# A change to a kernel

A Trainium2 kernel in Tile. Each change is traced through the code before it is run; then its result is given, and at the end why.

## The inputs

From the reference program:

~~~python
kernel_name = 'mk_recurrent_d1_jaxref_r2_63b9a3'
_drawn_inputs = setup_inputs
def setup_inputs(seed: int=0):
    np.random.seed(seed)
    _w = jnp.asarray
    def _L0_attn_setup():
        import jax, jax.numpy as jnp
        import numpy as np
        import math
        B, L, D, N = (8, 2048, 512, 16)
        key = jax.random.key(seed)
        k1, k2, k3, k4, k5, k6 = jax.random.split(key, 6)
        return {'x': jax.random.normal(k1, (B, L, D), dtype=jnp.float32), 'delta': jax.random.normal(k2, (D, N, 1), dtype=jnp.float32), 'alpha': jax.random.normal(k3, (D, N, 1), dtype=jnp.float32), 'beta': jax.random.normal(k4, (D, N, 1), dtype=jnp.float32), 'gamma': jax.random.normal(k5, (D, N), dtype=jnp.float32), 'omega': jax.random.normal(k6, (D,), dtype=jnp.float32)}
    _L0_attn_in = _L0_attn_setup()
    def _L0_ffn_setup():
        import jax, jax.numpy as jnp
        import numpy as np
        D_MODEL = 512
        NUM_EXPERTS = 8
        TOP_K = 2
        key = jax.random.key(seed)
        ks = jax.random.split(key, 5)
        scale = 1.0 / np.sqrt(D_MODEL)
        x = jax.random.normal(ks[0], (4, 1024, D_MODEL), dtype=jnp.float32)
        We = jax.random.uniform(ks[1], (NUM_EXPERTS, D_MODEL, D_MODEL), jnp.float32, -scale, scale)
        be = jax.random.uniform(ks[2], (NUM_EXPERTS, D_MODEL), jnp.float32, -scale, scale)
        Wg = jax.random.uniform(ks[3], (NUM_EXPERTS, D_MODEL), jnp.float32, -scale, scale)
        bg = jax.random.uniform(ks[4], (NUM_EXPERTS,), jnp.float32, -scale, scale)
        return {'x': x, 'We': We, 'be': be, 'Wg': Wg, 'bg': bg}
    _L0_ffn_in = _L0_ffn_setup()
    _d = {'L0_attn_x': _L0_attn_in['x'], 'L0_attn_delta': _L0_attn_in['delta'], 'L0_attn_alpha': _L0_attn_in['alpha'], 'L0_attn_beta': _L0_attn_in['beta'], 'L0_attn_gamma': _L0_attn_in['gamma'], 'L0_attn_omega': _L0_attn_in['omega'], 'L0_ffn_We': _L0_ffn_in['We'], 'L0_ffn_be': _L0_ffn_in['be'], 'L0_ffn_Wg': _L0_ffn_in['Wg'], 'L0_ffn_bg': _L0_ffn_in['bg']}
    _x0 = _d['L0_attn_x']
    _d['L0_attn_x'] = jax.random.normal(jax.random.fold_in(jax.random.key(seed), 1), (2, 4096, 512), dtype=_x0.dtype)
    del _x0
    return _d
def setup_inputs(seed=0):
    import zlib
    import numpy as np
    out = dict(_drawn_inputs(seed))
    spreads = {}
    factors = {'L0_ffn_be': 4.592}
    for name, (base, spread) in spreads.items():
        noise = np.random.default_rng([zlib.crc32(name.encode()), seed]).standard_normal(out[name].shape)
        drawn = base * np.exp(spread * noise) if base else spread * noise
        out[name] = jnp.asarray(drawn.astype(out[name].dtype))
    for name, factor in factors.items():
        out[name] = (out[name] * factor).astype(out[name].dtype)
    return out
~~~

## The kernel

This version passes the check below. Parts that the changes do not touch are left out, as marked.

~~~python
from contextlib import ExitStack
import concourse.bass as bass
import concourse.tile as tile
from concourse import mybir
from concourse.masks import make_identity
from concourse._compat import with_exitstack
FP = mybir.dt.float32
BF = mybir.dt.bfloat16
U32 = mybir.dt.uint32
I32 = mybir.dt.int32
AF = mybir.ActivationFunctionType
ALU = mybir.AluOpType
AX = mybir.AxisListType
P = 128
EPS = 1e-5
SX = 4
DOUBLED = 2
TO_ACT = (1, 2)
IL = 2
AHEAD = 7
READY = 5
TURNED = 3
TABLES = 8
BEHIND = 2
EARLY = 2
NOWHERE = float(1 << 20)
class InOrder:
    def __init__(self, tc):
        self.tc = tc
        self.last = {}
        self.info = mybir.DependencyInfo(
            mybir.DependencyClass.NoSync, mybir.DependencyReason.SCHED_ONLY
        )
        for name in ("tensor", "vector", "scalar", "gpsimd", "sync"):
            setattr(self, name, InOrderEngine(self, getattr(tc.nc, name)))
    def follow(self, made):
        before = self.last.get(made.ins.engine)
        if before is not None:
            self.tc.add_manual_dep(made.ins, before.name, self.info, reason="in order")
        self.last[made.ins.engine] = made.ins
        return made
class InOrderEngine:
    def __init__(self, order, engine):
        self.order = order
        self.engine = engine
    def __getattr__(self, name):
        make = getattr(self.engine, name)
        return lambda *args, **kwargs: self.order.follow(make(*args, **kwargs))
@with_exitstack
def tile_ssm_then_moe(
# ... lines 51 to 60 left out
    out: bass.AP,
    n_batch: int,
):
    nc = tc.nc
    C, _, D = x_rev.shape
    T = C * P
    NE = w_e.shape[0]
    KD = D // P
    N = params.shape[2] * P // D
    GD = P // N
    G = D // GD
    CB = C // n_batch
    NT = C + NE - 1
    QD = D // 4
    GQ = QD // GD
    NR = 4
    NP = GD // NR
    NS = 4
    TB = 6
    H = P // 2
    NB2 = n_batch // 2
    PSUM = bass.MemoryType.PSUM
    const = ctx.enter_context(tc.tile_pool(name="const", bufs=1))
    dram = ctx.enter_context(tc.tile_pool(name="dram", bufs=1, space=bass.MemoryType.DRAM))
    k_dram = dram.tile([D // IL, 2 * H * IL], FP)
    s_dram = dram.tile([T, D + SX], FP)
    yx_dram = dram.tile([T, 2 * D], FP)
    ident = const.tile([P, P], FP)
    x_idx = [const.tile([P, NT], U32, name=f"x_idx{r}") for r in range(2)]
    o_idx = [const.tile([P, NT], U32, name=f"o_idx{r}") for r in range(2)]
    e_idx = [const.tile([P, NT], I32, name=f"e_idx{r}") for r in range(2)]
    eps = const.tile([P, 1], FP)
    lo = const.tile([P, 2, C], BF)
    hi = const.tile([P, 2, C], BF)
    iota_s = const.tile([P, P], BF)
    token = const.tile([P, C, 2], BF)
    io = InOrder(tc)
    make_identity(io, ident)
    sm = const.tile([P, 6, 12], FP)
    io.gpsimd.memset(eps, EPS)
    big = const.tile([P, 5, QD * C], FP)
    def bc(ap, *shape):
        return ap.to_broadcast(list(shape))
    w_sb = big[:, 1:3, :].rearrange("p i (e k d) -> p (i e) k d", k=KD, d=D)
    be_sb = big[:, 4, 0 : NE * D].rearrange("p (e d) -> p e d", d=D)
    spare = {4: NE * D, 3: 0, 0: 0}
    def buffers(n, region, width):
        at = spare[region]
        spare[region] = at + n * width
        assert spare[region] <= QD * C
        return [big[:, region, at + i * width : at + (i + 1) * width] for i in range(n)]
    FIRST = AHEAD + 1
# ... lines 113 to 120 left out
    def gather(to, of, idx):
        io.gpsimd.indirect_dma_start(
            out=to, out_offset=None, in_=of,
            in_offset=bass.IndirectOffsetOnAxis(ap=idx, axis=0),
        )
    puts = []
    def scatter(to, r, j, of):
        put = io.gpsimd.indirect_dma_start(
            out=to, out_offset=bass.IndirectOffsetOnAxis(ap=o_idx[r][:, j : j + 1], axis=0),
            in_=of, in_offset=None, bounds_check=T - 1, oob_is_err=False,
        )
        for before in puts:
            tc.declare_no_dep(
                put.ins, before.ins, reason="each token has one slot: other rows"
            )
        puts.append(put)
    held_e = {}
    def experts_of(r, j, engine):
        n = 4
        key = (r, j // n, engine)
        if key not in held_e:
            j0 = j // n * n
            j1 = min(j0 + n, NT)
            _, held_e[key] = nc.values_load_multi_w_load_instructions(
                e_idx[r][0:1, j0:j1], engines=[engine], min_val=0, max_val=NE - 1,
                skip_runtime_bounds_check_because="a count of NE - 1 comparisons",
            )
        return held_e[key][j % n]
    work_list = [(r, j) for r in range(2) for j in range(NT)]
    def x_of(i):
        r, j = work_list[i]
        if r == 1 and j < FIRST:
            return x_b[j]
        return yx_b[i % len(yx_b)][:, D : 2 * D]
    def fetch(i):
        r, j = work_list[i]
        if r == 0 or j < FIRST:
            gather(x_of(i), x, x_idx[r][:, j : j + 1])
        if r == 1:
            gather(sg_b[j % len(sg_b)], s_dram[:, :], x_idx[r][:, j : j + 1])
    def fetch_first(i):
        r, j = work_list[i]
        gather(yx_b[i % len(yx_b)], yx_dram[:, :], x_idx[r][:, j : j + 1])
    def mean_of(i):
        m = sm[:, i % 6, :]
        io.vector.bn_stats(m[:, 0:6], x_of(i))
        io.vector.bn_aggr(m[:, 6:8], m[:, 0:6])
        io.scalar.activation(m[:, 8:9], m[:, 7:8], AF.Sqrt, bias=eps)
    def normalise(i):
# ... lines 170 to 183 left out
        )
    def turn(i, pt):
        xn = xn_b[i % len(xn_b)]
        for k in range(KD):
            io.tensor.transpose(pt[:, k, :], xn[:, k * P : (k + 1) * P], ident)
        io.scalar.copy(xnT_b[i % len(xnT_b)], pt.rearrange("p k t -> p (k t)"))
    def expert(i, pe):
        r, j = work_list[i]
        e = experts_of(r, j, mybir.EngineType.PE)
        xnT = xnT_b[i % len(xnT_b)]
        for k in range(KD):
            io.tensor.matmul(
                pe, xnT[:, k * P : (k + 1) * P],
                w_sb[:, bass.ds(e, 1), k, :].rearrange("p e d -> p (e d)"),
                start=k == 0, stop=k == KD - 1,
            )
    def bias_of(i):
        r, j = work_list[i]
        e = experts_of(r, j, mybir.EngineType.DVE)
        return be_sb[:, bass.ds(e, 1), :].rearrange("p e d -> p (e d)")
    def weights_of(i):
        sg = sg_b[work_list[i][1] % len(sg_b)]
        return sg[:, D : D + 1], sg[:, D + 1 : D + 2]
    def end_first(i, pe):
        r, j = work_list[i]
        yx = yx_b[i % len(yx_b)]
        io.vector.tensor_add(yx[:, 0:D], pe, bias_of(i))
        scatter(yx_dram[:, :], r, j, yx)
    def take_first(i):
        w1, w2 = weights_of(i)
        io.scalar.activation(
            y_b[i % len(y_b)], yx_b[i % len(yx_b)][:, 0:D], AF.Copy, scale=w1
        )
    def add_bias(i):
        w1, w2 = weights_of(i)
        y = y_b[i % len(y_b)]
        io.vector.scalar_tensor_tensor(y, bias_of(i), w2, y, ALU.mult, ALU.add)
    def add_expert(i, pe):
        w1, w2 = weights_of(i)
        y = y_b[i % len(y_b)]
        io.vector.scalar_tensor_tensor(y, pe, w2, y, ALU.mult, ALU.add)
        io.scalar.activation(g_b[i % len(g_b)], y, AF.Silu)
    def put_out(i):
        r, j = work_list[i]
        g, o = g_b[i % len(g_b)], o_b[i % len(o_b)]
        io.vector.tensor_mul(g, g, sg_b[j % len(sg_b)][:, 0:D])
        io.vector.tensor_add(o, g, yx_b[i % len(yx_b)][:, D : 2 * D])
        scatter(out, r, j, o)
    tabs, made = {}, []
    BC = 4
    NM = C // BC
    def make(r, b, buffers_of):
        cs = slice(b * BC, (b + 1) * BC)
        at, hot, val = buffers_of(b)
# ... lines 238 to 250 left out
    def put(table):
        r, b, at, val = made.pop(0)
        if b == 0:
            tabs[r] = table.tile([P, 2, NT], FP, tag="rt", name=f"tab{r}")
        for j in range(BC):
            c = b * BC + j
            io.tensor.matmul(
                tabs[r].rearrange("p f j -> p (f j)"), at[:, j, :],
                val[:, j].rearrange("p f j -> p (f j)"), start=c == 0, stop=c == C - 1,
            )
    def table_end(r, ef):
        ts = tabs[r]
        row, none = ef[:, 0, :], ef[:, 1, :]
        io.vector.tensor_copy(none, ts[:, 1, :])
        io.vector.scalar_tensor_tensor(row, ts[:, 0, :], float(H), none, ALU.mult, ALU.add)
        io.vector.tensor_scalar(x_idx[r], row, float(-H), 0.0, ALU.add, ALU.max)
        io.vector.tensor_scalar(none, ts[:, 0, :], 0.0, NOWHERE + H, ALU.is_equal, ALU.mult)
        io.vector.scalar_tensor_tensor(o_idx[r], row, float(-H), none, ALU.add, ALU.add)
    with ExitStack() as ab:
        abc = ab.enter_context(tc.tile_pool(name="ab_const", bufs=1))
        xn = big[:, 0:4, :].rearrange("p i (d c) -> p (i d) c", c=C)
        xs = [big[:, i, :].rearrange("p (d c) -> p d c", c=C) for i in range(4)]
        steps = abc.tile([P, P + 1], FP)
        assert 2 * CB == C and NP * n_batch <= NE
        mask = abc.tile([P, NE, C], BF)
        carry = mask[:, 0 : NP * n_batch]
        lnq = abc.tile([P, G], FP)
        q_half = abc.tile([P, G], FP)
        coef_p = abc.tile([P, G, NP], FP)
        stats = abc.tile([P, C, 4], FP)
        gate_b = abc.tile([P, NE], FP)
        flip = abc.tile([P, P], FP)
        logits = abc.tile([P, C, NE], FP)
        toep_b = abc.tile([P, TB, GD, H], FP)
        came_b = abc.tile([P, NS * NP * 2 * C], FP)
        came = came_b.rearrange("p (i d s c) -> p i d s c", i=NS, d=NP, s=2)
        work = ab.enter_context(tc.tile_pool(name="ab_work", bufs=2))
        ps_w = ab.enter_context(tc.tile_pool(name="ps_w", bufs=1, space=PSUM))
        ps_y = ab.enter_context(tc.tile_pool(name="ps_y", bufs=NR + 2, space=PSUM))
        ps_r = ab.enter_context(tc.tile_pool(name="ps_r", bufs=1, space=PSUM))
        iota_e = abc.tile([P, NE], FP)
        iota_f = abc.tile([P, NT], FP)
        tri = abc.tile([P, P], BF)
        ones = abc.tile([P, P], BF)
        def toep_of(g, half):
            return toep_b[half * H : (half + 1) * H, g % TB].rearrange("p h t -> p (h t)")
        def load_toep(g):
            src = k_dram[g * GD // IL : (g + 1) * GD // IL, 0:H]
            io.sync.dma_start(
                out=toep_of(g, g % 2).rearrange("p (h t) -> p h t", h=GD // IL),
                in_=bass.AP(
                    src.tensor, src.offset, [[IL, H], [2 * H * IL, GD // IL], [1, H * IL]]
                ),
            )
            return toep_b[:, g % TB].rearrange("p h t -> p (h t)").rearrange(
                "p (h t i) -> p h i t", i=IL, t=H
            )
        def double_toep(g):
            copy = io.scalar.copy if g % NS in TO_ACT else io.gpsimd.tensor_copy
            copy(toep_of(g, 1 - g % 2), toep_of(g, g % 2))
        def powers_of(u):
            powers = work.tile([P, NS, P + 1], FP, tag="powers")
            for i in range(NS):
                g = u * NS + i
                io.scalar.activation(powers[:, i, :], steps, AF.Exp, scale=lnq[:, g : g + 1])
            return powers
        def decay_of(u, n):
            g = u * NS + 2 * n
            decay = work.tile([P, 2, NP * 2 * C], FP, tag="decay")
            for i in range(2):
                io.scalar.activation(
                    decay[:, i, :], carry.rearrange("p s c -> p (s c)"), AF.Copy,
                    scale=q_half[:, g + i : g + i + 1],
                )
            return decay
        def turn_powers(u, powers):
            pw = ps_w.tile([P, NS, P], FP, tag="hw", name="pw")
            for i in range(NS):
                io.tensor.transpose(pw[:, i, :], powers[:, i, 0:P], ident)
            w = work.tile([P, NS, P], FP, tag="w", bufs=1)
            io.scalar.copy(w, pw)
            return w
        def by_seq(ap):
            return ap.rearrange("p i d (b c) -> p (i d) b c", b=NB2)
        def states(u, w):
            gs = slice(u * NS, (u + 1) * NS)
            for s in range(2):
                half = slice(s * H, (s + 1) * H)
                ph = ps_y.tile([P, NS, NP, C], FP, tag="py", name="ph")
                for i in range(NS):
                    g = u * NS + i
                    for r in range(NR):
                        at = g % GQ * GD + r * NP
                        io.tensor.matmul(
                            ph[32 * r : 32 * r + 32, i, :, :], w[half, i, 32 * r : 32 * r + 32],
                            xs[g // GQ][half, at : at + NP, :], start=True, stop=True,
                        )
                io.vector.tensor_mul(
                    by_seq(came[:, :, :, s])[:, :, :, 1:], by_seq(ph)[:, :, :, : C // NB2 - 1],
                    bc(
                        coef_p[:, gs, :].rearrange("p g d -> p (g d)").unsqueeze(2).unsqueeze(3),
                        P, NS * NP, NB2, C // NB2 - 1,
                    ),
                )
        def scan(n, decay):
            two = came[:, 2 * n : 2 * n + 2].rearrange("p i d s c -> p (i d s c)")
            io.vector.tensor_tensor_scan(
                two, decay.rearrange("p i k -> p (i k)"), two, 0.0, ALU.mult, ALU.add
            )
        def banks():
            return [ps_y.tile([P, NS, NP, C], FP, tag="py", name=f"py{r}") for r in range(NR)]
        def from_states(u, pys, powers):
            for i in range(NS):
                for s in range(2):
                    for r in range(NR):
                        rows = slice(32 * r, 32 * r + 32)
                        io.tensor.matmul(
                            pys[r][s * H : (s + 1) * H, i], powers[rows, i, H + 1 : P + 1],
                            came[rows, i, :, s], start=False, stop=False,
                        )
        def from_chunks(u, i, pys, toep):
            g = u * NS + i
            for r in range(NR):
                for d in range(NP):
                    ch = r * NP + d
                    for s in range(2):
                        half = slice(s * H, (s + 1) * H)
                        io.tensor.matmul(
                            pys[r][half, i, d, :], toep[half, ch // IL, ch % IL],
                            xs[g // GQ][half, g % GQ * GD + ch, :],
                            start=i == 0 and d == 0, stop=i == NS - 1 and d == NP - 1,
                        )
        def outputs_end(u, sq, pys):
            to = sq.rearrange("p c (s i r d) -> p s r i d c", i=NS, r=NR, d=NP)
            for r in range(NR):
                copy = io.vector.tensor_copy if r == 1 else io.scalar.copy
                copy(
                    to[:, u * NS % GQ // NS, r].rearrange("p i d c -> p c i d"),
                    pys[r].rearrange("p i d c -> p c i d"),
                )
        with ExitStack() as ph0:
            su = ph0.enter_context(tc.tile_pool(name="setup", bufs=1))
            xtp = ph0.enter_context(tc.tile_pool(name="xnT", bufs=2))
            LC = 4
            NQ = C // LC
            NX = 4
# ... lines 397 to 400 left out
            def load(q):
                io.sync.dma_start(
                    out=xt_b[q % NX], in_=x_rev[q * LC : (q + 1) * LC].rearrange("c p d -> p c d")
                )
            par = su.tile([P, 4, G], FP)
            om = su.tile([P, KD], FP)
            wg_sb = su.tile([P, KD, 32], FP)
# ... lines 408 to 420 left out
            own = su.tile([P, GD], FP)
# ... lines 422 to 435 left out
            pa = su.tile([P, 2, G], FP)
            q = su.tile([P, G], FP)
            coef = su.tile([P, G], FP)
# ... lines 439 to 442 left out
            def stats_of(q):
                st = xtp.tile([P, LC, 6], FP, tag="st")
                for i in range(LC):
                    io.vector.bn_stats(st[:, i, :], xt_b[q % NX][:, i, :])
                    io.vector.bn_aggr(stats[:, q * LC + i, 2:4], st[:, i, :])
            KT = D // IL // P
            NB = 4 * IL
# ... lines 450 to 480 left out
            k_ps = ps_r.tile([P, KT, IL, H], FP, tag="rt", name="k_ps")
# ... lines 482 to 499 left out
            own_p = su.tile([P, NP], FP)
# ... lines 501 to 506 left out
            def kernel_out():
                io.vector.tensor_copy(kp[:, :, :, H - 1 : 2 * H - 1], k_ps)
                io.vector.tensor_add(
                    kp[:, :, :, H - 1], kp[:, :, :, H - 1],
                    om.rearrange("p (k i) -> p k i", i=IL),
                )
                io.sync.dma_start(
                    out=k_dram.rearrange("(k p) m -> p k m", p=P),
                    in_=kp_flat.rearrange("p (k m) -> p k m", k=KT),
                )
            def root(q):
                rstd = stats[:, q * LC : (q + 1) * LC, 3]
                io.scalar.activation(rstd, rstd, AF.Sqrt, bias=eps)
            def rest(q):
                mean, rstd = (stats[:, q * LC : (q + 1) * LC, i] for i in (2, 3))
                io.vector.reciprocal(rstd, rstd)
                io.vector.scalar_tensor_tensor(mean, mean, -1.0, rstd, ALU.mult, ALU.mult)
            def apply(q, i, engine):
                c = q * LC + i
                shift, rstd = stats[:, c, 2:3], stats[:, c, 3:4]
                to, of = xn[:, :, c], xt_b[q % NX][:, i, :]
                if engine is io.scalar:
                    engine.activation(to, of, AF.Identity, bias=shift, scale=rstd)
                else:
                    engine.tensor_scalar(to, of, rstd, shift, ALU.mult, ALU.add)
            def turn_chunk(q, i):
                pt = ps_y.tile([P, KD, P], FP, tag="py", name="pt")
                for k in range(KD):
                    io.tensor.transpose(
                        pt[:, k, :], xn[:, k * P : (k + 1) * P, q * LC + i], ident
                    )
                io.scalar.copy(xt_b[q % NX][:, i, :], pt.rearrange("p k t -> p (k t)"))
            lqs_of = {}
            def gate(q):
                xnT = xt_b[q % NX].rearrange("p c (k t) -> p c k t", k=KD)
                lq = ps_y.tile([P, P], FP, tag="py", name="lq")
                for k in range(KD):
                    for i in range(LC):
                        io.tensor.matmul(
                            lq[32 * i : 32 * i + 32, :], wg_sb[:, k, :], xnT[:, i, k, :],
                            start=k == 0, stop=k == KD - 1,
                        )
                lqs_of[q] = xtp.tile([P, P], FP, tag="lqs", name="lqs")
                io.vector.tensor_copy(lqs_of[q], lq)
            def gate_end(q):
                lt = ps_y.tile([P, LC, 32], FP, tag="py", name="lt")
                io.tensor.transpose(lt.rearrange("p c j -> p (c j)"), lqs_of.pop(q), ident)
                io.vector.tensor_add(
                    logits[:, q * LC : (q + 1) * LC, :], lt[:, :, 0:NE],
                    bc(gate_b.unsqueeze(1), P, LC, NE),
                )
            toeps = {}
            root(0)
            rest(0)
            for q in range(NQ):
                if q + 1 < NQ:
                    stats_of(q + 1)
                apply(q, 0, io.scalar)
                for i in range(1, LC):
                    apply(q, i, io.vector if i == 1 and q in (0, 7, 9, NQ - 1) else io.gpsimd)
                if q == 0:
                    kernel_out()
                if q >= 1:
                    for i in range(LC):
                        turn_chunk(q - 1, i)
                if q >= 2:
                    gate_end(q - 2)
                if q + 1 < NQ:
                    root(q + 1)
                    rest(q + 1)
                if q >= 1:
                    gate(q - 1)
                if q + 3 < NQ:
                    load(q + 3)
                elif q + 3 == NQ:
                    toeps = {g: load_toep(g) for g in range(TB - 1)}
                if q == 3:
                    io.vector.memset(mask, 1.0)
                    io.vector.memset(mask[:, :, 0:1], 0.0)
                    io.vector.memset(
                        came_b.rearrange("p (k b c) -> p k b c", b=n_batch, c=2 * CB)[:, :, :, 0:1],
                        0.0,
                    )
                if q == 5:
                    w = {0: turn_powers(0, powers[0])}
                    decay = {(0, n): decay_of(0, n) for n in range(2)}
                if q == 7:
                    for tile_, pattern, base, cm in (
                        (iota_e, [[1, NE]], -NE, 0), (iota_f, [[1, NT]], 0, 0),
                        (iota_s, [[1, P]], 0, 0), (token[0:H, :, 0], [[1, C]], 1, 0),
                        (token[H:P, :, 0], [[1, C]], C + 1, 0),
                        (token[:, :, 1], [[0, C]], H - 1, -1),
                    ):
                        io.gpsimd.iota(
                            tile_, pattern=pattern, base=base, channel_multiplier=cm,
                            allow_small_or_imprecise_dtypes=True,
                        )
                    later = token[H:P, :, 1]
                    io.gpsimd.tensor_scalar(later, later, float(H), None, ALU.add)
                if q == 9:
                    io.gpsimd.memset(flip, 0.0)
# ... lines 608 to 617 left out
                    )
            for i in range(LC):
                turn_chunk(NQ - 1, i)
            for g in range(DOUBLED):
                double_toep(g)
            states(0, w.pop(0))
            for n in range(2):
                scan(n, decay.pop((0, n)))
                decay[1, n] = decay_of(1, n)
            w[1] = turn_powers(1, powers[1])
            pys0 = banks()
            from_chunks(0, 0, pys0, toeps.pop(0))
            toeps[TB - 1] = load_toep(TB - 1)
            double_toep(DOUBLED)
            gate_end(NQ - 2)
            gate(NQ - 1)
            from_chunks(0, 1, pys0, toeps.pop(1))
            toeps[TB] = load_toep(TB)
            double_toep(DOUBLED + 1)
            gate_end(NQ - 1)
        rt = ab.enter_context(tc.tile_pool(name="route", bufs=1))
        def rtile(name, shape=None, dt=FP):
            return rt.tile(shape or [P, C, NE], dt, name=name)
        te = rtile("te", [P, 4, NE])
        ef = rtile("ef", [P, 2, NT])
        te_i = rtile("te_i", [P, NE], I32)
        tmp = rtile("tmp")
        upto_t = rtile("upto")
        i32 = tmp.rearrange("p c e -> p (c e)").bitcast(I32).rearrange("p (f c) -> p f c", c=C)
        all_e = rtile("all_e", None, BF)
        oh = rtile("oh", None, BF)
        before = rtile("before", None, BF)
        tops = [rtile(f"top{r}", [P, C]) for r in range(2)]
        made_p = ab.enter_context(tc.tile_pool(name="made", bufs=1))
        def top_a(r):
            io.vector.tensor_reduce(tops[r], logits, AX.X, ALU.max)
            io.vector.tensor_tensor(
                oh, logits, bc(tops[r].unsqueeze(2), P, C, NE), ALU.is_equal
            )
        def top_b(r):
            io.vector.scalar_tensor_tensor(
                tmp, oh, -float(NE), bc(iota_e.unsqueeze(1), P, C, NE), ALU.mult, ALU.add
            )
            io.vector.tensor_reduce(lo[:, r, :], tmp, AX.X, ALU.min)
        def top_c(r):
            first = lo[:, r, :]
            io.vector.tensor_scalar(first, first, float(NE), None, ALU.add)
            io.vector.tensor_tensor(
                oh, bc(iota_e.unsqueeze(1), P, C, NE), bc(first.unsqueeze(2), P, C, NE),
                ALU.is_equal,
            )
        def top_d(r):
            if r == 0:
                io.vector.scalar_tensor_tensor(
                    logits, oh, -3.0e38, logits, ALU.mult, ALU.add
                )
            else:
                io.vector.tensor_sub(stats[:, :, 1], tops[1], tops[0])
        def less():
            io.scalar.activation(stats[:, :, 1], stats[:, :, 1], AF.Exp)
        def weights():
            w1, w2 = stats[:, :, 0], stats[:, :, 1]
            io.vector.tensor_scalar(w1, w2, 1.0, None, ALU.add)
            io.vector.reciprocal(w1, w1)
            io.vector.tensor_mul(w2, w1, w2)
        by_e = all_e.rearrange("p c e -> p (c e)").rearrange("p (e c) -> p e c", e=NE)
        upto = upto_t.rearrange("p c e -> p (c e)").rearrange("p (e c) -> p e c", e=NE)
        def count_all(r):
            tot = ps_r.tile([P, C, NE], FP, tag="rt", name=f"tot{r}")
            io.tensor.matmul(
                tot.rearrange("p c e -> p (c e)"), ones, oh.rearrange("p c e -> p (c e)"),
                start=True, stop=True,
            )
            io.scalar.copy(by_e, tot.rearrange("p c e -> p e c"))
        def count_before(r):
            pre = ps_r.tile([P, C, NE], FP, tag="rt", name=f"pre{r}")
            io.tensor.matmul(
                pre.rearrange("p c e -> p (c e)"), tri, oh.rearrange("p c e -> p (c e)"),
                start=True, stop=True,
            )
            io.scalar.copy(before, pre)
        n_t, ends, starts, one = (te[:, i, :] for i in range(4))
        row = ef[:, 0, :]
        def count_a(r):
            io.vector.tensor_tensor_scan(
                upto.rearrange("p e c -> p (e c)"), mask.rearrange("p e c -> p (e c)"),
                by_e.rearrange("p e c -> p (e c)"), 0.0, ALU.mult, ALU.add,
            )
            io.vector.tensor_scalar(te_i, upto[:, :, C - 1], float(P - 1), None, ALU.add)
            io.vector.tensor_scalar(te_i, te_i, 7, None, ALU.arith_shift_right)
            io.vector.tensor_copy(n_t, te_i)
            io.vector.memset(one, 1.0)
            io.vector.tensor_tensor_scan(ends, one, n_t, 0.0, ALU.mult, ALU.add)
            io.vector.tensor_sub(starts, ends, n_t)
            io.vector.tensor_scalar(starts, starts, float(P), None, ALU.mult)
        def count_b(r):
            io.vector.tensor_sub(upto, upto, by_e)
            io.vector.tensor_add(upto, upto, bc(starts.unsqueeze(2), P, NE, C))
        def tiles_of(r, es):
            if es[0] == 0:
                io.vector.memset(row, 0.0)
            for e in es:
                io.vector.scalar_tensor_tensor(
                    row, iota_f, ends[:, e : e + 1], row, ALU.is_ge, ALU.add
                )
            if es[-1] == NE - 2:
                io.vector.tensor_copy(e_idx[r], row)
        def place_a(r):
            io.vector.tensor_add(tmp, before, upto.rearrange("p e c -> p c e"))
            io.vector.tensor_mul(tmp, tmp, oh)
        def place_b(r):
            slot, slot_f = i32[:, 0, :], tops[1 - r]
            io.vector.tensor_reduce(slot_f, tmp, AX.X, ALU.add)
            io.vector.tensor_copy(slot, slot_f)
            io.vector.tensor_scalar(i32[:, 1, :], slot, 127, None, ALU.bitwise_and)
            io.vector.tensor_copy(lo[:, r, :], i32[:, 1, :])
            io.vector.tensor_scalar(i32[:, 1, :], slot, 7, None, ALU.arith_shift_right)
            io.vector.tensor_copy(hi[:, r, :], i32[:, 1, :])
        made_t = [
            (
                made_p.tile([P, BC, P], BF, name="at"),
                made_p.tile([P, BC, NT], BF, name="hot"),
                made_p.tile([P, BC, 2, NT], BF, name="val"),
# ... lines 741 to 750 left out
        def made_in(b):
            return made_t[b % 2]
        def keep_stats():
            ps = ps_w.tile([P, C, SX], FP, tag="hw", name="ps_stats")
            io.tensor.matmul(
                ps.rearrange("p c v -> p (c v)"), flip, stats.rearrange("p c v -> p (c v)"),
                start=True, stop=True,
            )
            io.scalar.copy(stats, ps)
            for s in range(2):
                half = slice(s * H, (s + 1) * H)
                io.sync.dma_start(out=s_rows[s][:, :, D : D + SX], in_=stats[half])
        s_rows = s_dram.rearrange("(s c t) v -> s t c v", s=2, t=H)
        w_all = big[:, 1:3, :].rearrange("p i (e k d) -> p (i e) k d", k=KD, d=D)
        def load_expert(e, half):
            ks = slice(half * KD // 2, (half + 1) * KD // 2)
            io.sync.dma_start(
                out=w_all[:, e, ks], in_=w_e[e].rearrange("(k p) h -> p k h", p=P)[:, ks]
            )
        def load_bias(e):
            io.sync.dma_start(out=be_sb[:, e, :], in_=b_e[:, e, :].to_broadcast([P, D]))
        def turn_early(i):
            turn(i, ps_y.tile([P, KD, P], FP, tag="py", name="pt"))
        NC = 16
        def sq_of(qi):
            return big[:, (4, 0, 4, 0)[qi], :].rearrange("p (c d) -> p c d", d=QD)
        def store(qi, part):
            h, n = part % 2, part // 2
            cs = slice(n * C * 2 // NC, (n + 1) * C * 2 // NC)
            io.sync.dma_start(
                out=s_rows[h][:, cs, D * qi // 4 : D * (qi + 1) // 4],
                in_=sq_of(qi)[h * H : (h + 1) * H, cs],
            )
        between = {}
        def at(n, f, *args):
            between.setdefault(n, []).append((f, args))
        parts = (
            (top_a,), (top_b,), (top_c,), (top_d,), (count_all,), (count_a,), (count_before,),
            (count_b,), (place_a,), (place_b,), (tiles_of, range(NE // 2)),
            (tiles_of, range(NE // 2, NE - 1)),
        )
        for r, ns in enumerate(((2, 4, 6, 6, 8, 8, 9, 10, 11, 12, 15, 15),
                                (12, 14, 14, 16, 52, 52, 53, 54, 55, 56, 58, 59))):
            for n, (part, *more) in zip(ns, parts):
                at(n, part, r, *more)
        at(17, less)
        at(19, weights)
        at(20, keep_stats)
        for b in range(NM):
            n = 18 + 2 * b
            at(n, make, 0, b, made_in)
            n += 2 if n % NS == 0 else 3
            at(n, put, ps_r)
        at(n, table_end, 0, ef)
        for part in range(NC):
            for qi in range(2):
                at(GQ * (qi + 1) + part, store, qi, part)
        for n, part in zip((0, 2, 4, 6, 7, 8, 9, 10), (12, 13, 14, 15, 8, 9, 10, 11)):
            at(GQ * 3 + n, store, 2, part)
        for e in range(NE):
            for half in range(2):
                n = 2 * e + half
                at(GQ * 2 + 1 + 2 * n, load_expert, e, half)
        for i in range(EARLY):
            at(G - 6, fetch, i)
            at(G - 4 + i, mean_of, i)
            at(G - 3 + i, normalise, i)
            at(G - 1, turn_early, i)
        first_of_group = (put, count_all, count_before)
        NU = G // NS
        for u in range(NU):
            pys = banks() if u else pys0
            late = 0 if u else 1
            for i in range(2 * late, NS):
                g = u * NS + i
                if g + TB - 1 < G:
                    toeps[g + TB - 1] = load_toep(g + TB - 1)
                if i == 1 + late:
                    from_states(u, pys, powers.pop(u))
                    if u + 2 < NU:
                        powers[u + 2] = powers_of(u + 2)
                    if u + 1 < NU:
                        states(u + 1, w.pop(u + 1))
                        for n in range(2):
                            scan(n, decay.pop((u + 1, n)))
                todo = between.pop(g, [])
                for f, args in todo:
                    if f in first_of_group:
                        f(*args)
                if i == 3 and u + 2 < NU:
                    for n in range(2):
                        decay[u + 2, n] = decay_of(u + 2, n)
                    w[u + 2] = turn_powers(u + 2, powers[u + 2])
                from_chunks(u, i, pys, toeps.pop(g))
                if g + DOUBLED < G and i < 3:
                    double_toep(g + DOUBLED)
                for f, args in todo:
                    if f not in first_of_group:
                        f(*args)
            outputs_end(u, sq_of(u * NS // GQ), pys)
            if g + DOUBLED < G:
                double_toep(g + DOUBLED)
        assert not between, between
        for part in range(NC // 2):
            store(2, part)
        for e in range(NE):
            load_bias(e)
        for part in range(NC):
            store(3, part)
    with ExitStack() as cc:
        mp = cc.enter_context(tc.tile_pool(name="more", bufs=1))
        ps_t = cc.enter_context(tc.tile_pool(name="ps_t2", bufs=2, space=PSUM))
        ps_e = cc.enter_context(tc.tile_pool(name="ps_e", bufs=5, space=PSUM))
        ps_tab = cc.enter_context(tc.tile_pool(name="ps_tab", bufs=1, space=PSUM))
        def more(n, width, name):
            return [mp.tile([P, width], FP, name=f"{name}{i}") for i in range(n)]
# ... lines 867 to 874 left out
        ready, turned, ended, held = EARLY, EARLY, 0, {}
        def make_ready(upto, before_ends):
            nonlocal ready
            for i in range(ready, min(upto, n - 1) + 1):
                if before_ends:
                    if i < NT:
                        mean_of(i)
                else:
                    normalise(i)
                    ready = i + 1
        def made_in_spare(b):
            low, high = (buf.bitcast(BF) for buf in (y_b[b % 2], g_b[b % 2]))
            return [
                low[:, 0 : BC * P].rearrange("p (c t) -> p c t", c=BC),
                low[:, BC * P : BC * (P + NT)].rearrange("p (c t) -> p c t", c=BC),
                high[:, 0 : BC * 2 * NT].rearrange("p (c f t) -> p c f t", c=BC, f=2),
            ]
# ... lines 892 to 894 left out
        for i in range(n + 1):
# ... lines 896 to 919 left out
            for what in ("turn", "expert") if i >= EARLY else ("expert", "turn"):
                if what == "turn":
                    for ii in range(turned, min(i + 2 + (i >= 4), n - 1) + 1):
                        turn(ii, ps_t.tile([P, KD, P], FP, name="pt"))
                        turned = ii + 1
                elif i < n:
                    held[i] = ps_e.tile([P, D], FP, tag="pe", name="pe")
# ... lines 927 to 943 left out
):
# ... lines 945 to 948 left out
    B, L, D = x.shape
    N = np.asarray(L0_attn_gamma).shape[-1]
    NE = np.asarray(L0_ffn_We).shape[0]
    C, KD = B * L // P, D // P
    def by_state(a):
        return np.asarray(a).reshape(D * N // P, P).T
# ... lines 955 to 972 left out
    args = [
        nc.dram_tensor(k, a.shape, mybir.dt.from_np(a.dtype), kind="ExternalInput").ap()
        for k, a in arrays.items()
    ]
    args.append(nc.dram_tensor("out_0", (C * P, D), FP, kind="ExternalOutput").ap())
# ... lines 978 to 982 left out
~~~

## The check

Each version is built for the chip and then run in the instruction-level simulator with its race detector on. The run must end, and the outputs must be finite and agree with the reference within bounds. A version can fail by a data race, a semaphore race, a deadlock, NaN or inf, wrong values, a read of memory that it has not written, or a refusal by the build. The simulator fills memory that was never written with NaN and refuses most reads of bytes that still belong to an earlier tile. Tile gives a tile its slot at its first write; tiles of one tag take their slots in the order in which the code first writes them, while other ready work may be reordered; a deadlock over slots is found when the kernel is built.

## Change 1, to the kernel above

~~~diff
--- before.py
+++ after.py
@@ -70,7 +70,7 @@
     GD = P // N
     G = D // GD
     CB = C // n_batch
-    NT = C + NE - 1
+    NT = C + NE - 2
     QD = D // 4
     GQ = QD // GD
     NR = 4
@@ -271,9 +271,9 @@
         xn = big[:, 0:4, :].rearrange("p i (d c) -> p (i d) c", c=C)
         xs = [big[:, i, :].rearrange("p (d c) -> p d c", c=C) for i in range(4)]
         steps = abc.tile([P, P + 1], FP)
-        assert 2 * CB == C and NP * n_batch <= NE
+        assert 2 * CB == C and NP * NB2 <= NE
         mask = abc.tile([P, NE, C], BF)
-        carry = mask[:, 0 : NP * n_batch]
+        carry = mask[:, 0:NP]
         lnq = abc.tile([P, G], FP)
         q_half = abc.tile([P, G], FP)
         coef_p = abc.tile([P, G, NP], FP)
@@ -282,16 +282,24 @@
         flip = abc.tile([P, P], FP)
         logits = abc.tile([P, C, NE], FP)
         toep_b = abc.tile([P, TB, GD, H], FP)
-        came_b = abc.tile([P, NS * NP * 2 * C], FP)
-        came = came_b.rearrange("p (i d s c) -> p i d s c", i=NS, d=NP, s=2)
+        came_b = abc.tile([P, 2 * NS * NP * C], FP)
+        came = came_b.rearrange("p (s i d c) -> p s i d c", s=2, i=NS, d=NP)
         work = ab.enter_context(tc.tile_pool(name="ab_work", bufs=2))
         ps_w = ab.enter_context(tc.tile_pool(name="ps_w", bufs=1, space=PSUM))
-        ps_y = ab.enter_context(tc.tile_pool(name="ps_y", bufs=NR + 2, space=PSUM))
+        ps_y = ab.enter_context(tc.tile_pool(name="ps_y", bufs=1, space=PSUM))
         ps_r = ab.enter_context(tc.tile_pool(name="ps_r", bufs=1, space=PSUM))
         iota_e = abc.tile([P, NE], FP)
         iota_f = abc.tile([P, NT], FP)
         tri = abc.tile([P, P], BF)
         ones = abc.tile([P, P], BF)
+        NK = NR + 2
+        taken = 0
+        def bank(shape, name, n=None):
+            nonlocal taken
+            if n is None:
+                n = taken
+                taken += 1
+            return ps_y.tile(shape, FP, tag=f"py{n % NK}", name=name)
         def toep_of(g, half):
             return toep_b[half * H : (half + 1) * H, g % TB].rearrange("p h t -> p (h t)")
         def load_toep(g):
@@ -314,13 +322,13 @@
                 g = u * NS + i
                 io.scalar.activation(powers[:, i, :], steps, AF.Exp, scale=lnq[:, g : g + 1])
             return powers
-        def decay_of(u, n):
-            g = u * NS + 2 * n
-            decay = work.tile([P, 2, NP * 2 * C], FP, tag="decay")
-            for i in range(2):
+        def decay_of(u):
+            decay = work.tile([P, NS, NP * C], FP, tag="decay")
+            for i in range(NS):
+                g = u * NS + i
                 io.scalar.activation(
-                    decay[:, i, :], carry.rearrange("p s c -> p (s c)"), AF.Copy,
-                    scale=q_half[:, g + i : g + i + 1],
+                    decay[:, i, :], carry.rearrange("p d c -> p (d c)"), AF.Copy,
+                    scale=q_half[:, g : g + 1],
                 )
             return decay
         def turn_powers(u, powers):
@@ -332,33 +340,31 @@
             return w
         def by_seq(ap):
             return ap.rearrange("p i d (b c) -> p (i d) b c", b=NB2)
-        def states(u, w):
+        def states(u, w, s, decay):
             gs = slice(u * NS, (u + 1) * NS)
-            for s in range(2):
-                half = slice(s * H, (s + 1) * H)
-                ph = ps_y.tile([P, NS, NP, C], FP, tag="py", name="ph")
-                for i in range(NS):
-                    g = u * NS + i
-                    for r in range(NR):
-                        at = g % GQ * GD + r * NP
-                        io.tensor.matmul(
-                            ph[32 * r : 32 * r + 32, i, :, :], w[half, i, 32 * r : 32 * r + 32],
-                            xs[g // GQ][half, at : at + NP, :], start=True, stop=True,
-                        )
-                io.vector.tensor_mul(
-                    by_seq(came[:, :, :, s])[:, :, :, 1:], by_seq(ph)[:, :, :, : C // NB2 - 1],
-                    bc(
-                        coef_p[:, gs, :].rearrange("p g d -> p (g d)").unsqueeze(2).unsqueeze(3),
-                        P, NS * NP, NB2, C // NB2 - 1,
-                    ),
-                )
-        def scan(n, decay):
-            two = came[:, 2 * n : 2 * n + 2].rearrange("p i d s c -> p (i d s c)")
+            half = slice(s * H, (s + 1) * H)
+            ph = bank([P, NS, NP, C], "ph", u * NR + s)
+            for i in range(NS):
+                g = u * NS + i
+                for r in range(NR):
+                    at = g % GQ * GD + r * NP
+                    io.tensor.matmul(
+                        ph[32 * r : 32 * r + 32, i, :, :], w[half, i, 32 * r : 32 * r + 32],
+                        xs[g // GQ][half, at : at + NP, :], start=True, stop=True,
+                    )
+            io.vector.tensor_mul(
+                by_seq(came[:, s])[:, :, :, 1:], by_seq(ph)[:, :, :, : C // NB2 - 1],
+                bc(
+                    coef_p[:, gs, :].rearrange("p g d -> p (g d)").unsqueeze(2).unsqueeze(3),
+                    P, NS * NP, NB2, C // NB2 - 1,
+                ),
+            )
+            all_s = came[:, s].rearrange("p i d c -> p (i d c)")
             io.vector.tensor_tensor_scan(
-                two, decay.rearrange("p i k -> p (i k)"), two, 0.0, ALU.mult, ALU.add
-            )
-        def banks():
-            return [ps_y.tile([P, NS, NP, C], FP, tag="py", name=f"py{r}") for r in range(NR)]
+                all_s, decay.rearrange("p i k -> p (i k)"), all_s, 0.0, ALU.mult, ALU.add
+            )
+        def banks(u):
+            return [bank([P, NS, NP, C], f"py{r}", u * NR + r) for r in range(NR)]
         def from_states(u, pys, powers):
             for i in range(NS):
                 for s in range(2):
@@ -366,7 +372,7 @@
                         rows = slice(32 * r, 32 * r + 32)
                         io.tensor.matmul(
                             pys[r][s * H : (s + 1) * H, i], powers[rows, i, H + 1 : P + 1],
-                            came[rows, i, :, s], start=False, stop=False,
+                            came[rows, s, i], start=False, stop=False,
                         )
         def from_chunks(u, i, pys, toep):
             g = u * NS + i
@@ -530,16 +536,16 @@
                 else:
                     engine.tensor_scalar(to, of, rstd, shift, ALU.mult, ALU.add)
             def turn_chunk(q, i):
-                pt = ps_y.tile([P, KD, P], FP, tag="py", name="pt")
+                pt = bank([P, KD, P], "pt")
                 for k in range(KD):
                     io.tensor.transpose(
                         pt[:, k, :], xn[:, k * P : (k + 1) * P, q * LC + i], ident
                     )
                 io.scalar.copy(xt_b[q % NX][:, i, :], pt.rearrange("p k t -> p (k t)"))
             lqs_of = {}
-            def gate(q):
+            def gate(q, n=None):
                 xnT = xt_b[q % NX].rearrange("p c (k t) -> p c k t", k=KD)
-                lq = ps_y.tile([P, P], FP, tag="py", name="lq")
+                lq = bank([P, P], "lq", n)
                 for k in range(KD):
                     for i in range(LC):
                         io.tensor.matmul(
@@ -548,8 +554,8 @@
                         )
                 lqs_of[q] = xtp.tile([P, P], FP, tag="lqs", name="lqs")
                 io.vector.tensor_copy(lqs_of[q], lq)
-            def gate_end(q):
-                lt = ps_y.tile([P, LC, 32], FP, tag="py", name="lt")
+            def gate_end(q, n=None):
+                lt = bank([P, LC, 32], "lt", n)
                 io.tensor.transpose(lt.rearrange("p c j -> p (c j)"), lqs_of.pop(q), ident)
                 io.vector.tensor_add(
                     logits[:, q * LC : (q + 1) * LC, :], lt[:, :, 0:NE],
@@ -589,7 +595,7 @@
                     )
                 if q == 5:
                     w = {0: turn_powers(0, powers[0])}
-                    decay = {(0, n): decay_of(0, n) for n in range(2)}
+                    decay = {0: decay_of(0)}
                 if q == 7:
                     for tile_, pattern, base, cm in (
                         (iota_e, [[1, NE]], -NE, 0), (iota_f, [[1, NT]], 0, 0),
@@ -620,21 +626,20 @@
                 turn_chunk(NQ - 1, i)
             for g in range(DOUBLED):
                 double_toep(g)
-            states(0, w.pop(0))
-            for n in range(2):
-                scan(n, decay.pop((0, n)))
-                decay[1, n] = decay_of(1, n)
+            for half in range(2):
+                states(0, w[0], half, decay[0])
+            decay[1] = decay_of(1)
             w[1] = turn_powers(1, powers[1])
-            pys0 = banks()
+            pys0 = banks(0)
             from_chunks(0, 0, pys0, toeps.pop(0))
             toeps[TB - 1] = load_toep(TB - 1)
             double_toep(DOUBLED)
-            gate_end(NQ - 2)
-            gate(NQ - 1)
+            gate_end(NQ - 2, NR)
+            gate(NQ - 1, NR + 1)
             from_chunks(0, 1, pys0, toeps.pop(1))
             toeps[TB] = load_toep(TB)
             double_toep(DOUBLED + 1)
-            gate_end(NQ - 1)
+            gate_end(NQ - 1, NR)
         rt = ab.enter_context(tc.tile_pool(name="route", bufs=1))
         def rtile(name, shape=None, dt=FP):
             return rt.tile(shape or [P, C, NE], dt, name=name)
@@ -659,13 +664,23 @@
                 tmp, oh, -float(NE), bc(iota_e.unsqueeze(1), P, C, NE), ALU.mult, ALU.add
             )
             io.vector.tensor_reduce(lo[:, r, :], tmp, AX.X, ALU.min)
+        def hot(r):
+            io.vector.tensor_tensor(
+                oh, bc(iota_e.unsqueeze(1), P, C, NE), bc(lo[:, r, :].unsqueeze(2), P, C, NE),
+                ALU.is_equal,
+            )
         def top_c(r):
             first = lo[:, r, :]
             io.vector.tensor_scalar(first, first, float(NE), None, ALU.add)
-            io.vector.tensor_tensor(
-                oh, bc(iota_e.unsqueeze(1), P, C, NE), bc(first.unsqueeze(2), P, C, NE),
-                ALU.is_equal,
-            )
+            if r == 0:
+                hot(0)
+        def by_number():
+            first, second, swap = lo[:, 0, :], lo[:, 1, :], stats[:, :, 0]
+            io.vector.tensor_tensor(swap, first, second, ALU.is_gt)
+            io.vector.tensor_tensor(hi[:, 1, :], first, second, ALU.max)
+            io.vector.tensor_tensor(first, first, second, ALU.min)
+            io.vector.tensor_copy(second, hi[:, 1, :])
+            hot(0)
         def top_d(r):
             if r == 0:
                 io.vector.scalar_tensor_tensor(
@@ -677,9 +692,14 @@
             io.scalar.activation(stats[:, :, 1], stats[:, :, 1], AF.Exp)
         def weights():
             w1, w2 = stats[:, :, 0], stats[:, :, 1]
-            io.vector.tensor_scalar(w1, w2, 1.0, None, ALU.add)
-            io.vector.reciprocal(w1, w1)
-            io.vector.tensor_mul(w2, w1, w2)
+            best, more = tops
+            io.vector.tensor_scalar(best, w2, 1.0, None, ALU.add)
+            io.vector.reciprocal(best, best)
+            io.vector.tensor_mul(w2, best, w2)
+            io.vector.tensor_sub(more, w2, best)
+            io.vector.tensor_mul(more, more, w1)
+            io.vector.tensor_add(w1, best, more)
+            io.vector.tensor_sub(w2, w2, more)
         by_e = all_e.rearrange("p c e -> p (c e)").rearrange("p (e c) -> p e c", e=NE)
         upto = upto_t.rearrange("p c e -> p (c e)").rearrange("p (e c) -> p e c", e=NE)
         def count_all(r):
@@ -770,7 +790,7 @@
         def load_bias(e):
             io.sync.dma_start(out=be_sb[:, e, :], in_=b_e[:, e, :].to_broadcast([P, D]))
         def turn_early(i):
-            turn(i, ps_y.tile([P, KD, P], FP, tag="py", name="pt"))
+            turn(i, bank([P, KD, P], "pt", G + i))
         NC = 16
         def sq_of(qi):
             return big[:, (4, 0, 4, 0)[qi], :].rearrange("p (c d) -> p c d", d=QD)
@@ -784,22 +804,21 @@
         between = {}
         def at(n, f, *args):
             between.setdefault(n, []).append((f, args))
-        parts = (
-            (top_a,), (top_b,), (top_c,), (top_d,), (count_all,), (count_a,), (count_before,),
-            (count_b,), (place_a,), (place_b,), (tiles_of, range(NE // 2)),
-            (tiles_of, range(NE // 2, NE - 1)),
-        )
-        for r, ns in enumerate(((2, 4, 6, 6, 8, 8, 9, 10, 11, 12, 15, 15),
-                                (12, 14, 14, 16, 52, 52, 53, 54, 55, 56, 58, 59))):
-            for n, (part, *more) in zip(ns, parts):
-                at(n, part, r, *more)
-        at(17, less)
-        at(19, weights)
-        at(20, keep_stats)
+        for n, part, *more in (
+            (2, top_a, 0), (4, top_b, 0), (4, top_c, 0), (5, top_d, 0), (5, top_a, 1),
+            (8, top_b, 1), (8, top_c, 1), (8, top_d, 1), (8, by_number), (9, count_all, 0),
+            (9, count_a, 0), (9, less), (10, count_before, 0), (12, count_b, 0), (12, weights),
+            (12, place_a, 0), (13, place_b, 0), (13, hot, 1), (14, keep_stats),
+            (16, tiles_of, 0, range(NE // 2)), (17, tiles_of, 0, range(NE // 2, NE - 1)),
+            (52, count_all, 1), (52, count_a, 1), (53, count_before, 1), (53, count_b, 1),
+            (56, place_a, 1), (57, place_b, 1), (57, tiles_of, 1, range(NE // 2)),
+            (60, tiles_of, 1, range(NE // 2, NE - 1)),
+        ):
+            at(n, part, *more)
         for b in range(NM):
-            n = 18 + 2 * b
+            n = 20 + b // 2 * NS + b % 2
             at(n, make, 0, b, made_in)
-            n += 2 if n % NS == 0 else 3
+            n += 3
             at(n, put, ps_r)
         at(n, table_end, 0, ef)
         for part in range(NC):
@@ -819,7 +838,7 @@
         first_of_group = (put, count_all, count_before)
         NU = G // NS
         for u in range(NU):
-            pys = banks() if u else pys0
+            pys = banks(u) if u else pys0
             late = 0 if u else 1
             for i in range(2 * late, NS):
                 g = u * NS + i
@@ -829,18 +848,17 @@
                     from_states(u, pys, powers.pop(u))
                     if u + 2 < NU:
                         powers[u + 2] = powers_of(u + 2)
-                    if u + 1 < NU:
-                        states(u + 1, w.pop(u + 1))
-                        for n in range(2):
-                            scan(n, decay.pop((u + 1, n)))
                 todo = between.pop(g, [])
                 for f, args in todo:
                     if f in first_of_group:
                         f(*args)
-                if i == 3 and u + 2 < NU:
-                    for n in range(2):
-                        decay[u + 2, n] = decay_of(u + 2, n)
-                    w[u + 2] = turn_powers(u + 2, powers[u + 2])
+                if i >= 2 and u + 1 < NU:
+                    states(u + 1, w[u + 1], i - 2, decay[u + 1])
+                if u + 2 < NU:
+                    if i == 2:
+                        decay[u + 2] = decay_of(u + 2)
+                    elif i == 3:
+                        w[u + 2] = turn_powers(u + 2, powers[u + 2])
                 from_chunks(u, i, pys, toeps.pop(g))
                 if g + DOUBLED < G and i < 3:
                     double_toep(g + DOUBLED)
~~~

### Trace

1. The hunks, in the diff's order.
   - `NT = C + NE - 2`: one slot tile fewer in `x_idx`, `o_idx`, `e_idx`, `iota_f`, `ef`, the table and `work_list`.
   - `carry = mask[:, 0:NP]` and its assert: the scan mask now covers one half.
   - `came_b` and `came`: dim `s` moves outermost.
   - `ps_y` goes to `bufs=1` with tags `py0` to `py5` through `bank`.
   - `decay_of(u)`: one tile for four groups.
   - `states(u, w, s, decay)`: one half, with its own scan. `scan` is gone.
   - `from_states` indexes `came[rows, s, i]`. `turn_chunk`, `gate`, `gate_end`, `turn_early` and `banks` take named banks.
   - The setup tail calls the new forms.
   - `hot`, `by_number` and new `weights`: the two chosen experts are ordered by number, using `lo`, `hi[:, 1]`, `stats[:, :, 0]` and `tops`.
   - The `at(...)` schedule is rewritten, including `make`/`put` at `20 + b // 2 * NS + b % 2` and `n += 3`.
   - The main loop moves `states`, `decay_of` and `turn_powers`.

2. Constants: C = 8192/128 = 64, D = 512, NE = 8, KD = 4, N = 16, GD = 8, G = 64, n_batch = 2, CB = 32, NB2 = 1, NP = 2, NS = 4, NR = 4, GQ = 16, NM = 16, H = 64. NT goes from 71 to 70.

3. Are 70 tiles enough? With eight experts the sum of ceil(n_e/128) can reach 71. After `by_number`, round 0 holds the lower-numbered expert, never 7, and round 1 the higher one, never 0. Seven experts give at most floor((8192 + 7·127)/128) = 70. `lo` holds e - 8 at that point, exact in bf16, and `first` and `second` become min and max. The count fits.

4. Do the weights follow the swap? `swap` = 1 when first > second. `more = (w2 - best) * swap`, `w1 = best + more`, `w2 = w2 - more`: with swap 0 they are best and w2, with swap 1 exchanged. `swap` is written at g=8 in `stats[:, :, 0]`, while `less` touches only column 1. `tops` is read by `top_d(1)` at 8 and reused at 12. `place_b(0)` writes `tops[1]` at 13, after `weights`. Right.

5. Who holds `oh`? `hot(0)` in `top_c(0)` at g=4 feeds `top_d(0)` at 5. `top_a(1)` rewrites it at 5, and `top_b(1)` reads it at 8. `by_number` writes round 0's at 8, for `count_all`, `count_before` and `place_a(0)` at 9, 10 and 12. `hot(1)` at 13 reads `lo[:, 1, :]`, which `place_b(0)` leaves alone, and it stays for 52 to 56. `hi[:, 1]` is scratch until `place_b(1)`. The local `hot` unpacked in `make` is its own name. Consistent in the printed lines; `make` is partly left out.

6. The scan. Each half of `came` is [NS, NP, C] = 512 elements, and `decay` is [NS, 128] = 512. `came_b` viewed as `(k b c)` with b=2, c=64 gives k=8 and 1024 elements, so each 64-chunk row's first element is zeroed; the mask zeroes column 0 of each row as well. `by_seq` with b=1 writes columns 1 to 63 from 0 to 62. Each half keeps its own sequence (4096/64 = 64 chunks), so the layout agrees.

7. PSUM count: `ps_w` 1, `ps_y` six tags of one bank, `ps_r` 1, in all 8 banks. Each `ps_y` tile is at most [4, 2, 64] or [4, 128] fp32 = 2 KiB, which the Trainium skill's PSUM page gives as one bank.

8. Could the bank rotation lock? For u, `pys` uses 4u to 4u+3 mod 6 and `ph` of u+1 uses 4u+4 and 4u+5, which are disjoint. `banks(u+1)` reuses 4u+4 and 4u+5 after the `tensor_mul` reads, and 4u+6 ≡ 4u and 4u+7 ≡ 4u+1 after `outputs_end(u)`. All of these are issued earlier. In setup, `gate_end(62 // 4 ...)`-style calls use 4, 5, 4 against `pys0` in 0 to 3. The early turns use 64 and 65, tags 4 and 5, against 60 to 63, tags 0 to 3. No cycle. (The setup calls are exactly `gate_end(NQ - 2, NR)`, `gate(NQ - 1, NR + 1)` and `gate_end(NQ - 1, NR)`.)

9. `work` tiles. `decay[u+2]` is first written at i=2, after `states(u+1, ..., 0)`. Two slots hold u+1 and u+2, and decay[u] was last read at u-1, i=3. `w` has one slot: `turn_powers(u+2)` at i=3 follows `states(u+1, ..., 1)`. `came` is overwritten only at i=2, after `from_states(u)` at i=1 (i=2 for u=0, earlier in the same trip). Ordered.

10. `made_t` reuse: b=0 and 1 are made at 20 and 21 and put at 23 and 24; b=2 is made at 24, after `put` 1, because `put` is in `first_of_group`. Buffer 0 was consumed at 23. b=3 at 25 follows `put` 1. `made.pop(0)` stays first in, first out.

11. The last trip: b=15 gives n = 20 + 7·4 + 1 = 49, plus 3 = 52. So `put` of b=15 and `table_end` both sit at g=52. The new list also has `(52, count_all, 1)` and `(52, count_a, 1)`. Before the change the last put was 18 + 30 = 48, plus 2 = 50, two groups before `count_all(1)`. Do the two collide in `ps_r`?

12. `tabs[r] = table.tile([P, 2, NT], FP, tag="rt", ...)` and `tot = ps_r.tile([P, C, NE], FP, tag="rt", ...)` share tag `rt` of a pool with `bufs=1`. `tab0` gets the slot at g=23 and frees it only after its last accessors: the matmuls of `put` b=15 (`stop=c == C - 1`) and the reads of `ts` in `table_end`.

13. The order at g=52: `at(n, part, *more)` ran for the whole list before the loop over b, so `between[52]` starts with `count_all`, `count_a`, then `put`, `table_end`. The first pass `if f in first_of_group: f(*args)` runs in list order: `count_all(1)`, then `put`. `table_end` comes in the second pass, after `count_a(1)`.

14. Could the scheduler swap them? Both matmul groups go through `io.tensor`, and `follow` adds `add_manual_dep(made.ins, before.name, ...)` from each PE instruction to the previous one. So `put` b=15 must follow the `tot1` matmul. The `tot1` matmul needs slot `rt`, hence the release of `tab0`, hence `put` b=15 and `table_end(0)`. On the vector queue, `table_end(0)` also follows `count_a(1)`, which reads `by_e`, copied from `tot1`. Two closed cycles, independent of timing or data.

15. Remaining places: `keep_stats` at 14 shares `hw` with `turn_powers` but reads its tile at once. `assert not between` holds, since all keys lie in 2 to 63. `count_before(1)` at 53 comes after the cycle.

16. Weighing: the reordering of experts, the tile count, the scan layout and the bank rotation hold in the printed lines. The `rt` slot at g=52 is asked for by `tot1` while `tab0` still has a forced-later write and read. This is met on every schedule, when slots are assigned during the build. The forecast is a deadlock over the slot.

Verdict before the run: it deadlocks (chance of passing: 3 in 100).

### Result

The version deadlocked.

~~~text
DeadlockException: Deadlock detected!
Tile tot1_3828 (needed by I-3829, InstMatmult from kernel.py::48) is waiting for a slot of tag 'rt' of pool 'ps_r' (bufs=1); all of that tag's slots are held by tab0_2467.
If the tiles on a line above must be live at the same time, raise bufs= for their tag or give some of them another tag.
  line 996, in kernel: with tile.TileContext(nc) as tc:
~~~

## Trying a fix

Step 14 found it: `tot1_3828`, needed by matmul `I-3829`, waits for the one `rt` slot of `ps_r` held by `tab0_2467`, whose last `put` and `table_end` are queued later at g=52. The repair must issue both before `count_all(1)`; moving its schedule entry keeps the single bank.

~~~diff
--- before.py
+++ after.py
@@ -811,5 +811,5 @@
             (12, place_a, 0), (13, place_b, 0), (13, hot, 1), (14, keep_stats),
             (16, tiles_of, 0, range(NE // 2)), (17, tiles_of, 0, range(NE // 2, NE - 1)),
-            (52, count_all, 1), (52, count_a, 1), (53, count_before, 1), (53, count_b, 1),
+            (53, count_all, 1), (53, count_a, 1), (53, count_before, 1), (53, count_b, 1),
             (56, place_a, 1), (57, place_b, 1), (57, tiles_of, 1, range(NE // 2)),
             (60, tiles_of, 1, range(NE // 2, NE - 1)),
~~~

At g=52 only `put` and `table_end` remain, so `tab0` is released before `tot1` asks for the slot. At 53 the first pass issues `count_all` then `count_before`, whose scalar copies free `rt` in turn; `count_a` and `count_b` follow in order, before `place_a` at 56. No bank is added. The risk left is a fault that the deadlock hid, chiefly in the left-out parts of `make` or the tail with 70 tiles. Chance of passing: 88 in 100.

The patched version passed the check.

The patched version passed, though it was not run on a chip. The patch cures the slot cycle and keeps the rest of the change; it gives up only the place of `count_all(1)` and `count_a(1)` at g=52. The forecast's "only `put` and `table_end` remain" is false: `at(GQ * 3 + n, store, 2, part)` also puts `store` of part 14 at 52. That call uses no PSUM slot. "The repair must issue both before `count_all(1)`" is also too strict. With the slot shared and `tab0` first written before `tot1`, the last `put` must come before the `tot1` matmul on the PE queue, but `table_end(0)` has only to come before `count_a(1)` on the vector queue, as no earlier vector instruction waits for `tot1`.

## Why change 1 failed

A tag with one slot serves one live tile, so the old tile's last write and read have to be able to run before the next tile's first write. `bufs=1` sets the first half of that rule, and `follow`, which chains each engine's instructions, makes the traced order binding. In the original kernel the last `put` and `table_end(0)` stood at 50, ahead of `count_all(1)` at 52.

On a chip. The build stops while the instructions are being ordered, so no program exists and nothing reaches a chip.

The trace in hindsight. The forecast of a deadlock was right. Steps 11 to 14 decided it and hold.

Step 9 is false where it says "`came` is overwritten only at i=2". `states(u + 1, w[u + 1], i - 2, decay[u + 1])` runs under `i >= 2`, so half 0 is overwritten at i=2 and half 1 at i=3, both after `from_states(u)`.

Step 8 quotes "`gate_end(62 // 4 ...)`", which is not in the code; its own parenthesis gives the printed calls.

Step 5 rested partly on `make`, whose body is partly left out. The patched version, differing only in two schedule numbers, passed, so the doubts about 70 tiles, the weights, the scan layout, `ps_y` and `made_t` are settled for the check.

To carry over. When a schedule of helpers is renumbered, compute the last trip of every loop that fills it. For each tag, check that neither the engines' order nor the data makes the last write or read of the tile that holds a slot wait for the first write of the tile that needs it. Tracing those accesses before that first write is one sure way where every engine keeps the traced order, but it is not the only one. Where two helpers land on one key, follow the insertion order and any filter that splits the list.
